# A change to a kernel

A Trainium2 kernel in Tile. Each change is traced through the code before it is run; then its result is given, and at the end why.

## The inputs

The reference program's inputs, by name, type and shape:

~~~text
x: float32 [32, 128, 56, 56]
L0_conv_dw_weight: float32 [4, 128, 128]
L0_conv_dw_bias: float32 [4, 128]
L0_conv_fc1_w: float32 [33, 128]
L0_conv_fc1_b: float32 [33]
L0_conv_fc2_w: float32 [4, 33]
L0_conv_fc2_b: float32 [4]
L0_conv_ds_weight: float32 [128, 1, 3, 3]
L0_conv_ds_bias: float32 [128]
L1_conv_coeffs: float32 [10]
L2_conv_Wq: float32 [512, 64]
L2_conv_bq: float32 [512]
L2_conv_Wk: float32 [512, 64]
L2_conv_bk: float32 [512]
L2_conv_Wv: float32 [128, 128]
L2_conv_bv: float32 [128]
L2_conv_Wp: float32 [128, 1, 3, 3]
L2_conv_bp: float32 [128]
L3_conv_norm_w: float32 [128]
L3_conv_norm_b: float32 [128]
L3_conv_in_proj_w: float32 [512, 128]
L3_conv_conv_w: float32 [256, 4]
L3_conv_conv_b: float32 [256]
L3_conv_x_proj_w: float32 [40, 256]
L3_conv_dt_proj_w: float32 [256, 8]
L3_conv_dt_proj_b: float32 [256]
L3_conv_A_log: float32 [256, 16]
L3_conv_D: float32 [256]
L3_conv_out_proj_w: float32 [128, 256]
~~~

## The kernel

This version passes the check below. Parts that the changes do not touch are left out, as marked.

~~~python
from contextlib import ExitStack, contextmanager
from functools import partial
import numpy as np
import concourse.bass as bass
import concourse.tile as tile
from concourse import mybir
from concourse.bass import ds
from concourse.masks import make_identity
from concourse._compat import with_exitstack
F32 = mybir.dt.float32
F32R = mybir.dt.float32r
AF = mybir.ActivationFunctionType
ALU = mybir.AluOpType
AX = mybir.AxisListType
P = 128
H = W = 56
L = H * W
ROWS = 8
CH = ROWS * W
NCH = L // CH
HALO = 5
PW = W + 2 * HALO
UNROLL = 6
PREP = 17.5
PACE = (1.3, 0.8, 1.0, 1.0, 1.0, 0.0, 1.6)
REST = 92
G = 32
NG = P // G
BIAS = 3 * G
KEXP = 4
HID = 33
TEMP = 34.0
DILATIONS = (1, 3, 5)
NSPL = 10
NKNOT = 14
GMIN, GMAX = -2.0, 2.0
KNOTS = ((2, 4, 6, 8), (10, 12, 1, 3), (5, 7, 9, 11))
SUMS = ((0, 0), (0, 1), (1, 1), (1, 2), (2, 0), (2, 1), (2, 2))
HEADS = 8
GRID = 8
P2 = GRID * GRID
D2 = L // HEADS
ATT_EPS = 1e-7
DI = 2
NST = 16
DTR = 8
LOW = 32
B_ROW, C_ROW = 0, 64
DT_ROWS = (16, 24)
DCONV = 4
Q = 64
NB = DI * P // Q
NPAIR = NST // 2
STEPS = NPAIR * DI
AHEAD = 2
LAG = 3
FIRST, SECOND = 8, 4
READY = 12
GN_EPS = 1e-5
LN_EPS = 1e-5
# ... lines 61 to 63 left out
    def __init__(self, engine, step, ahead):
        self.engine, self.step, self.ahead = engine, step, ahead
        self.calls, self.reads, self.writes = [], [], []
        self.cost = self.bytes = self.ready = self.due = self.load = 0.0
        self.table = None
        self.next, self.fresh = [], []
class Plan:
    HOP = {"tensor": 0.24, "vector": 0.17, "scalar": 0.13, "gpsimd": 0.1, "sync": 0.2}
    STEP = 4.5
    WINDOW = 12
    RATE, LANDING = 2e5, 1.8
    TABLE = 1.28
    NEVER = 1e18
    GATE, BUSY = 3.413, 1.27
    PATIENCE = {"tensor": 0, "scalar": 0, "gpsimd": 0, "vector": 0, "sync": 0.0}
    def __init__(self, nc, tc):
        self.nc, self.tc = nc, tc
        self.works = None
        self.tiles, self.pitch = {}, {}
        self.step, self.ahead = 0, 0
        self.group = None
        for engine in ("tensor", "vector", "scalar", "gpsimd", "sync"):
            setattr(self, engine, Engine(self, engine))
    def start(self, ahead=0):
        self.works = []
        self.at(0, ahead)
    def at(self, step, ahead=0):
        self.step, self.ahead = step, ahead
    @contextmanager
    def together(self, share=1):
        self.group = Work(None, self.step, self.ahead)
        yield
        w, self.group = self.group, None
        if self.works is not None:
            w.cost = w.cost / share + 0.1 * (share > 1)
            self.works.append(w)
# ... lines 100 to 104 left out
        w.engine = engine
# ... lines 106 to 112 left out
    def region(self, ap):
        name = ap.tensor.name
        dims = ap.ap
        if ap.space == bass.MemoryType.DRAM and name not in self.pitch:
            return None
        pitch = self.pitch.get(name, dims[0][0])
        r0, c0 = divmod(ap.offset, pitch)
        r1, c1 = r0, c0
# ... lines 121 to 126 left out
    def price(self, w, engine, method, args, kw):
# ... lines 128 to 136 left out
        elif engine == "scalar":
            if method == "activation" and args[2] in (AF.Exp, AF.Tanh, AF.Ln):
                w.table = "ln" if args[2] == AF.Ln else "exp"
            columns = sum(isinstance(kw.get(k), bass.AP) for k in ("bias", "scale"))
            w.cost += 0.06 + 8.34e-4 * n + 0.09 * columns + 0.03 * (args[1].space != bass.MemoryType.PSUM)
        elif engine == "gpsimd":
# ... lines 143 to 153 left out
    def link(self):
        seen, uses, born = {}, {}, {}
        for i, w in enumerate(self.works):
            before = set()
            for writing, regions in ((False, w.reads), (True, w.writes)):
                for r in regions:
                    if r is None:
# ... lines 161 to 199 left out
    def attempt(self, born, behind):
        works = self.works
        waits = [0] * len(works)
        for i, w in enumerate(works):
            w.ready = 0.0
            for k in w.next + behind.get(i, []):
                waits[k] += 1
        left = dict(self.uses)
# ... lines 208 to 210 left out
        for name, (pool, tag, bufs) in self.tiles.items():
            slots[pool, tag] = [0.0] * bufs
            held[pool, tag] = []
        done = [False] * len(works)
        for i, w in enumerate(works):
            if not waits[i]:
                ready[w.engine].append(i)
        out = []
        while len(out) < len(works):
# ... lines 220 to 259 left out
            for name in self.used[i]:
                left[name] -= 1
                if not left[name]:
                    t = self.tiles[name][:2]
                    slots[t].append(end + self.HOP[e])
                    held[t].remove(name)
            for k in w.next + behind.get(i, []):
                v = works[k]
                waits[k] -= 1
# ... lines 269 to 273 left out
    def run(self, at, w, loads):
        left = w.cost
        while left > 0.0:
            k = int(at / self.GATE)
            speed = 1.0 if loads.get(k - 1, 0.0) >= self.BUSY else 0.5
            stay = min((k + 1) * self.GATE + 1e-9 - at, left / speed)
            loads[k] = loads.get(k, 0.0) + stay * speed * w.load / w.cost
            at, left = at + stay, left - stay * speed
        return at
    def issue(self):
        order, works = self.order(), self.works
        self.works = None
        with self.tc.manual_schedule():
            for i in order:
                for call in works[i].calls:
                    call()
class Engine:
    def __init__(self, plan, name):
        self.plan, self.name = plan, name
    def __getattr__(self, method):
        return lambda *args, **kw: self.plan.add(self.name, method, args, kw)
class Rotation:
    def __init__(self, plan, pool, name, bufs):
        self.plan, self.pool, self.name, self.bufs = plan, pool, name, bufs
    def tile(self, shape, dtype, tag, name, bufs=None):
        kw = {} if bufs is None else {"bufs": bufs}
        t = self.pool.tile(shape, dtype, tag=tag, name=name, **kw)
        self.plan.tiles[t.tensor.name] = (self.name, tag, bufs or self.bufs)
        return t
@with_exitstack
def tile_conv_stack(ctx: ExitStack, tc: tile.TileContext, out: bass.AP, x: bass.AP, w: dict):
    nc = tc.nc
    B = x.shape[0]
    plan = Plan(nc, tc)
    def pool(name, bufs, **kw):
        return Rotation(plan, ctx.enter_context(tc.tile_pool(name=name, bufs=bufs, **kw)), name, bufs)
    const = ctx.enter_context(tc.tile_pool(name="const", bufs=1))
    small = pool("small", 2)
# ... lines 312 to 316 left out
    dramp = ctx.enter_context(tc.tile_pool(name="dramp", bufs=1, space=bass.MemoryType.DRAM))
# ... lines 318 to 321 left out
    def load(name, shape, src=None):
        t = const.tile(list(shape), F32, tag=name, name=name)
        nc.sync.dma_start(t[:], w[name] if src is None else src)
        return t
    def setup(cols, dtype=F32, name="setup"):
        return wide.tile([P, cols], dtype, tag="wide", name=name)
# ... lines 328 to 333 left out
    fc2b = load("fc2b", [P, KEXP], w["fc2b"].to_broadcast([P, KEXP]))
    wqT = load("wqT", [P2 + 1, HEADS * P2])
    wkT = load("wkT", [P2 + 1, HEADS * P2])
    wv = load("wv", [P, P])
    normw = load("normw", [P, 1])
# ... lines 339 to 345 left out
    ident = const.tile([P, P], F32, name="ident")
    make_identity(nc, ident[:])
    jmat = const.tile([P, P], F32, name="jmat")
    nc.vector.memset(jmat[:], 1.0 / P)
    ids = const.tile([P, G], F32, name="ids")
# ... lines 351 to 353 left out
    sums = const.tile([P, Q], F32, name="sums")
    nc.vector.tensor_add(sums[:], ident[:, 0:Q], ident[:, Q : 2 * Q])
    ones4 = const.tile([P, NST], F32, name="ones4")
# ... lines 357 to 359 left out
    sel = const.tile([P, NST, Q], F32R, name="sel")
    nc.vector.tensor_copy(sel[:], ones4[:].unsqueeze(2).to_broadcast([P, NST, Q]))
    low = load("low", [P, 2])
    dtT = const.tile([P, DI * P], F32R, name="dtTr")
    dtw = setup(DI * P, name="t")
    nc.sync.dma_start(dtw[:], w["dtT"])
    nc.vector.tensor_copy(dtT[:], dtw[:])
    nc.vector.scalar_tensor_tensor(dtT[:], dtT[:], low[:, 1:2], dtw[:], ALU.mult, ALU.add)
    def column(name, value):
        t = const.tile([P, 1], F32, name=name)
        nc.vector.memset(t[:], value)
        return t
    mhalf = column("mhalf", -0.5)
    one = column("one", 1.0)
    lneps = column("lneps", LN_EPS)
    tiny = column("tiny", 1e-30)
    def stacked(name, scale, bias):
        taps = const.tile([P, NG * 3], F32, name=f"{name}s")
        nc.sync.dma_start(taps[:], w[name])
        t = const.tile([P, NG, 3, G], F32, name=f"{name}T")
        for c in range(NG):
            for i in range(3):
                nc.vector.tensor_scalar(
                    t[:, c, i, :], ids[:], taps[:, 3 * c + i : 3 * c + i + 1], scale, ALU.mult, ALU.mult
                )
        if bias:
            brow = setup(P, name="g")
            nc.sync.dma_start(brow[BIAS : BIAS + 1, :], w[f"{name}b"])
            nc.vector.tensor_scalar_mul(
                t[BIAS : BIAS + 1, :, 0, :], brow[BIAS : BIAS + 1, :].rearrange("p (c j) -> p c j", c=NG), scale
            )
        return t
    dsT = stacked("ds", 0.5, True)
    wpT = stacked("wp", 1.0, False)
    wpb = load("wpb", [P, 1])
    ddiag = const.tile([P, DI, P], F32, name="ddiag")
    for db in range(DI):
        nc.vector.tensor_scalar_mul(ddiag[:, db, :], ident[:], dvec[:, db : db + 1])
    NM = NKNOT - 2
    cpad = const.tile([P, NSPL + 4], F32, name="cpad")
    nc.vector.memset(cpad[:], 0.0)
    nc.sync.dma_start(cpad[:, 2 : 2 + NSPL], w["coeffs"].to_broadcast([P, NSPL]))
    pc = small.tile([P, NM], F32, tag="pc", name="pc", bufs=1)
# ... lines 403 to 407 left out
    pa = small.tile([P, NM], F32, tag="pa", name="pa", bufs=1)
    py_ = small.tile([P, NM], F32, tag="py", name="py", bufs=1)
    p2 = small.tile([P, NM], F32, tag="p2", name="p2", bufs=1)
    p3 = small.tile([P, NM], F32, tag="p3", name="p3", bufs=1)
    nc.scalar.activation(pa[:], pc[:], AF.Abs)
    nc.scalar.activation(py_[:], pa[:], AF.Ln, bias=tiny[:, 0:1])
    nc.scalar.activation(py_[:], py_[:], AF.Exp, scale=1.0 / 3.0)
    for _ in range(3):
        nc.vector.tensor_mul(p2[:], py_[:], py_[:])
        nc.vector.tensor_mul(p3[:], p2[:], py_[:])
        nc.vector.tensor_sub(p3[:], p3[:], pa[:])
        nc.vector.tensor_scalar(p2[:], p2[:], 3.0, 1e-30, ALU.mult, ALU.add)
        nc.vector.reciprocal(p2[:], p2[:])
# ... lines 421 to 425 left out
    kneg = const.tile([P, len(KNOTS)], F32, name="kneg")
    wspl = const.tile([P, len(SUMS), G], F32, name="wspl")
    cs = small.tile([P, len(SUMS)], F32, tag="csum", name="csum", bufs=1)
    nc.vector.memset(cs[:], 0.0)
    for s, knots in enumerate(KNOTS):
        for k, m in enumerate(knots):
            rows = slice(G * k, G * k + G)
            nc.vector.memset(kneg[rows, s : s + 1], -GMIN - m * (GMAX - GMIN) / (NKNOT - 1))
            for i, (f, s1) in enumerate(SUMS):
# ... lines 435 to 438 left out
    bv1 = const.tile([P, 2], F32, name="bv1")
    nc.vector.memset(bv1[:], 1.0)
    nc.sync.dma_start(bv1[:, 0:1], w["bv"])
    winT = const.tile([P, DCONV, DI * P], F32, name="winT")
    nc.sync.dma_start(winT[:], w["convwT"].to_broadcast([P, DCONV * DI * P]).rearrange("p (k e) -> p k e", k=DCONV))
# ... lines 444 to 448 left out
    cbT = const.tile([P, DI * P], F32R, name="cbT")
# ... lines 450 to 456 left out
    onesr = const.tile([P, 1], F32R, name="onesr")
# ... lines 458 to 460 left out
    xts = [const.tile([P, L], F32, name=f"xt{k}") for k in range(3)]
    sts = [const.tile([P, NCH, 6], F32, name=f"st{k}") for k in range(2)]
    xns = [const.tile([P, CH + DCONV - 1], F32, name=f"xn{k}") for k in range(3)]
    dbls = [const.tile([P, CH], F32R, name=f"dbl{k}") for k in range(2)]
    xcs = [const.tile([P, DI, CH], F32, name=f"xc{k}") for k in range(2)]
    halves = [[const.tile([P, 2, CH], F32, name=f"{n}{k}") for k in range(2 * DI)] for n in ("delta", "du")]
    sz = const.tile([P, DI, CH], F32, name="sz")
    delta = const.tile([P, DI, CH], F32, name="delta")
    du = const.tile([P, DI, CH], F32, name="du")
    padded = [dramp.tile([P, PW * PW], F32, name=f"padded{k}") for k in range(2)]
    onesd = dramp.tile([1, NG * ROWS * PW], F32, name="onesd")
    zero = setup(HALO * PW, name="t")
    nc.vector.memset(zero[:], 0.0)
    for pd in padded:
        nc.sync.dma_start(pd[:, 0 : HALO * PW], zero[:])
        nc.sync.dma_start(pd[:, (HALO + H) * PW :], zero[:])
    ones = setup(NG * ROWS * PW // 48, name="g")
    nc.vector.memset(ones[:], 1.0)
    nc.sync.dma_start(onesd[:].rearrange("a (p f) -> (a p) f", p=48), ones[:48, :])
    ycs = [const.tile([P, ROWS, PW], F32, name=f"yc{k}") for k in range(2)]
    for yc in ycs:
        nc.vector.memset(yc[:], 0.0)
    plan.pitch = {pd[:].tensor.name: PW * PW for pd in padded} | {onesd[:].tensor.name: NG * ROWS * PW}
    nc = plan
    def psum(cols=CH, rows=P):
        t = ps_mm.tile([P, 512], F32, tag="mm", name="mm")
        return t[:rows, :cols]
    class Stats:
        def __init__(self, xt, st=None):
            self.xt, self.done = xt, 0
            self.st = small.tile([P, NCH, 6], F32, tag="st", name="st") if st is None else st
        def take(self, upto):
            while self.done < upto:
                j = self.done
                nc.vector.bn_stats(self.st[:, j, :], self.xt[:, j * CH : (j + 1) * CH])
                self.done += 1
    def group_stats(st):
        mv = small.tile([P, 2], F32, tag="mv", name="mv")
        nc.vector.bn_aggr(mv[:], st[:].rearrange("p a b -> p (a b)"))
        pm = psum(1)
        nc.tensor.matmul(pm, gmat[:], mv[:, 0:1], start=True, stop=True)
        mg = small.tile([P, 1], F32, tag="mg", name="mg")
        nc.vector.tensor_copy(mg[:], pm)
        dm = small.tile([P, 1], F32, tag="dm", name="dm")
        nc.vector.tensor_sub(dm[:], mv[:, 0:1], mg[:])
        vv = small.tile([P, 1], F32, tag="vv", name="vv")
        nc.vector.scalar_tensor_tensor(vv[:], dm[:], dm[:, 0:1], mv[:, 1:2], ALU.mult, ALU.add)
        pv = psum(1)
        nc.tensor.matmul(pv, gmat[:], vv[:], start=True, stop=True)
        ve = small.tile([P, 1], F32, tag="ve", name="ve")
        nc.vector.tensor_scalar_add(ve[:], pv, GN_EPS)
        rs = small.tile([P, 1], F32, tag="rs", name="rs")
        nc.gpsimd.tensor_tensor(rs[:], ve[:], mhalf[:], ALU.pow)
        return mg, rs, ve, dm
    def silu(dst, ps):
        t = tmp.tile([P, CH], F32, tag="v", name="t")
        nc.scalar.activation(t[:], ps, AF.Tanh)
        nc.vector.scalar_tensor_tensor(dst, t[:], 1.0, ps, ALU.add, ALU.mult)
    turn = [0]
    def store_rows(pd, r0, rows, write):
        yc = ycs[turn[0] % 2]
        turn[0] += 1
        write(yc[:, 0:rows, HALO : HALO + W])
        o = (HALO + r0) * PW
        nc.sync.dma_start(pd[:, o : o + rows * PW], yc[:, 0:rows, :].rearrange("p r c -> p (r c)"))
    def load_stack(pd, j, dil, bias):
        t = stk.tile([P, NG, ROWS * PW], F32, tag="stack", name="stack")
        with plan.together():
            for k in range(3):
                o = (HALO + j * ROWS + (k - 1) * dil) * PW
                nc.sync.dma_start(
                    t[G * k : G * k + G], pd[:, o : o + ROWS * PW].rearrange("(c p) f -> p c f", c=NG)
                )
            if bias:
                nc.sync.dma_start(t[BIAS : BIAS + 1], onesd[:].rearrange("a (c f) -> a c f", c=NG))
        return t
    def depthwise(t, dil, weights, bias):
        ps = psum()
        for i in range(3):
            rows = BIAS + 1 if bias and i == 0 else BIAS
            o = HALO + (i - 1) * dil
            with plan.together(NG):
                for c in range(NG):
                    nc.tensor.matmul(
                        ps[G * c : G * c + G, :].rearrange("p (r c) -> p r c", c=W),
                        weights[:rows, c, i, :],
                        t[:rows, c, :].rearrange("p (r c) -> p r c", c=PW)[:, :, o : o + W],
                        start=(i == 0),
                        stop=(i == 2),
                        tile_position=(0, G * c),
                    )
        return ps
    def dynamic_conv(xt, st):
        first = Stats(xt)
        for j in range(NCH):
            first.take(j + 1)
            yield 1.0
        mg, rs, _, dm = group_stats(first.st)
        yield 3.0
        pooled = small.tile([P, 1], F32, tag="pooled", name="pooled")
        nc.vector.tensor_mul(pooled[:], dm[:], rs[:])
        ph = psum(1, HID)
        nc.tensor.matmul(ph, fc1T[:], pooled[:], start=True, stop=True)
        hid = small.tile([HID, 1], F32, tag="hid", name="hid")
        nc.vector.tensor_scalar(hid[:], ph, fc1b[:, 0:1], 0.0, ALU.add, ALU.max)
        pl = psum(KEXP)
        nc.tensor.matmul(pl, hid[:].to_broadcast([HID, P]), fc2T[:], start=True, stop=True)
        att = small.tile([P, KEXP], F32, tag="att", name="att")
        nc.vector.tensor_add(att[:], pl, fc2b[:])
        mx = small.tile([P, 1], F32, tag="mx", name="mx")
# ... lines 571 to 576 left out
        attr = small.tile([P, KEXP], F32, tag="attr", name="attr")
        nc.vector.tensor_scalar_mul(attr[:], att[:], rs[:, 0:1])
        aggT = small.tile([P, P], F32, tag="aggT", name="aggT", bufs=1)
# ... lines 580 to 582 left out
        prod = small.tile([P, KEXP], F32, tag="attb", name="attb")
        nc.vector.tensor_mul(prod[:], att[:], dwb[:])
        aggb = small.tile([P, 1], F32, tag="aggb", name="aggb")
        nc.vector.tensor_reduce(aggb[:], prod[:], AX.X, ALU.add)
        pm = psum(1)
        nc.tensor.matmul(pm, aggT[:], mg[:], start=True, stop=True)
        nc.vector.tensor_sub(aggb[:], aggb[:], pm)
        yield 6.0
        pd = padded[0]
        def aggregate(j):
            ps = psum()
            nc.tensor.matmul(ps, aggT[:], xt[:, j * CH : (j + 1) * CH], start=True, stop=True)
            def write(dst):
                nc.scalar.activation(
                    dst, ps.rearrange("p (r c) -> p r c", c=W), AF.Identity, bias=aggb[:, 0:1]
                )
            store_rows(pd, j * ROWS, ROWS, write)
        for j in range(3):
            aggregate(j)
            yield 1.0
        steps = [(j, dil) for j in range(NCH) for dil in DILATIONS]
        stacks = [load_stack(pd, *steps[0], True)]
        yield 2.0
        after = Stats(xt, st)
        for i, (j, dil) in enumerate(steps):
            if dil == DILATIONS[0] and j + 3 < NCH:
                aggregate(j + 3)
                yield 1.0
            if i + 1 < len(steps):
                stacks.append(load_stack(pd, *steps[i + 1], True))
            ps = depthwise(stacks[i], dil, dsT, True)
            cols = slice(j * CH, (j + 1) * CH)
            g = tmp.tile([P, CH], F32, tag="v", name="g")
            silu(g[:], ps)
# ... lines 617 to 619 left out
            yield 3.0
        after.take(NCH)
        yield 2.0
    def spline(xt, st):
        mg, rs, ve, _ = group_stats(st)
        ab = small.tile([P, 3], F32, tag="ab", name="ab")
        kpu = (NKNOT - 1) / (GMAX - GMIN)
        nc.vector.tensor_scalar_mul(ab[:, 0:1], rs[:], -kpu)
        nc.vector.tensor_mul(ab[:, 1:2], ve[:], rs[:])
        nc.vector.tensor_scalar_mul(ab[:, 2:3], mg[:], -1.0)
        top = small.tile([P, 1], F32, tag="top", name="top")
        nc.scalar.activation(top[:], ab[:, 1:2], AF.Identity, bias=mg[:, 0:1], scale=GMAX)
        pab = psum(3 * NG)
        for c in range(NG):
            for k in range(4):
                nc.tensor.matmul(
                    pab[G * k : G * k + G, 3 * c : 3 * c + 3],
                    ident[:, G * c : G * c + G],
                    ab[:],
                    start=True,
                    stop=True,
                    tile_position=(0, G * k),
                )
        pab = pab.rearrange("p (c t) -> p c t", t=3)
        scl = small.tile([P, NG], F32, tag="scl", name="scl")
        nc.vector.tensor_copy(scl[:].unsqueeze(2), pab[:, :, 0:1])
        bia = small.tile([P, NG, 3], F32, tag="bia", name="bia")
        nc.vector.tensor_mul(
            bia[:], kneg[:].unsqueeze(1).to_broadcast([P, NG, 3]), pab[:, :, 1:2].to_broadcast([P, NG, 3])
        )
        nc.vector.tensor_add(bia[:], bia[:], pab[:, :, 2:3].to_broadcast([P, NG, 3]))
        def load_u(j):
            t = stk.tile([P, NG, ROWS * PW], F32, tag="stack", name="stack")
            with plan.together():
                for k in range(4):
                    for c in range(NG):
                        nc.sync.dma_start(
                            t[G * k : G * k + G, c, 0:CH], xt[G * c : G * c + G, j * CH : (j + 1) * CH]
                        )
            return t
        us = [load_u(0)]
        after = Stats(xt)
        yield 6.0
        for j in range(NCH):
            if j + 1 < NCH:
                us.append(load_u(j + 1))
            u = us[j]
            xs = xt[:, j * CH : (j + 1) * CH]
            hats = wide.tile([P, NG, 3, CH], F32, tag="wide", name="hats")
            for c in range(NG):
                for s in range(3):
                    nc.scalar.activation(
                        hats[:, c, s, :], u[:, c, 0:CH], AF.Abs, bias=bia[:, c, s : s + 1]
                    )
                nc.scalar.activation(hats[:, c], hats[:, c], AF.Relu, bias=one[:, 0:1], scale=scl[:, c : c + 1])
                yield 3.6
            ind = tmp.tile([P, CH], F32, tag="v", name="ind")
            nc.gpsimd.tensor_scalar(ind[:], xs, top[:, 0:1], clast, ALU.is_ge, ALU.mult)
            def combined(f):
                ps = psum()
                mine = [i for i, (f1, _) in enumerate(SUMS) if f1 == f]
                for i in mine:
                    with plan.together(NG):
                        for c in range(NG):
                            nc.tensor.matmul(
                                ps[G * c : G * c + G, :],
                                wspl[:, i, :],
                                hats[:, c, SUMS[i][1], :],
                                start=(i == mine[0]),
                                stop=(i == mine[-1]),
                                tile_position=(0, G * c),
                            )
                return ps
            ps = combined(2)
            nc.vector.tensor_add(xs, xs, ps)
            nc.gpsimd.tensor_add(xs, xs, ind[:])
            after.take(j)
            yield 2.2
            for f in range(2):
                ps = combined(f)
                sq = tmp.tile([P, CH], F32, tag="v", name="sq")
                nc.scalar.activation(sq[:], ps, AF.Square)
                cube = tmp.tile([P, CH], F32, tag="v", name="cube")
                nc.vector.tensor_mul(cube[:], sq[:], ps)
                nc.gpsimd.tensor_add(xs, xs, cube[:])
                yield 1.7
        after.take(NCH)
        return after.st
    def linear_attention(xt, st):
        mg, rs, _, _ = group_stats(st)
        nm = small.tile([P, 2], F32, tag="nm", name="nm")
        nc.vector.memset(nm[:], 0.0)
        nc.vector.tensor_scalar_mul(nm[:, 0:1], mg[:], -1.0)
        mcell = small.tile([P, 1], F32, tag="mcell", name="mcell")
        nc.vector.tensor_scalar_mul(mcell[:], mg[:], float(L) / P2)
        yield 3.0
        ws = wide.tile([P, NG, 3, CH], F32, tag="wide", name="ws")
        ws = ws[:].rearrange("p a b c -> p (a b c)")
        at = [0]
        def piece(cols, rows=P):
            at[0] += cols
            return ws[:rows, at[0] - cols : at[0]]
        s1 = piece(H * GRID)
        nc.vector.tensor_reduce(s1, xt[:].rearrange("p (a b) -> p a b", b=W // GRID), AX.X, ALU.add)
        s2 = piece(P2)
        nc.vector.tensor_reduce(
            s2.rearrange("p (a b) -> p a b", a=GRID),
            s1.rearrange("p (a r b) -> p a b r", a=GRID, b=GRID),
            AX.X,
            ALU.add,
        )
        nc.vector.tensor_scalar(s2, s2, mcell[:, 0:1], rs[:, 0:1], ALU.subtract, ALU.mult)
        pt = psum(P, P2)
        nc.tensor.transpose(pt, s2, ident[:])
        poolT = piece(P, P2 + 1)
        nc.scalar.activation(poolT[:P2, :], pt, AF.Copy, scale=float(P2) / L)
        nc.vector.memset(poolT[P2 : P2 + 1, :], 1.0)
        yield 6.0
        pk = psum(HEADS * P2)
        nc.tensor.matmul(pk, poolT, wkT[:], start=True, stop=True)
        k = piece(HEADS * P2)
        nc.scalar.activation(k, pk, AF.Relu)
        qT = piece(HEADS * P, P2)
        for g in range(2):
            pq = psum(4 * P, P2)
            for i in range(4):
                h = 4 * g + i
                nc.tensor.matmul(
                    pq[:, i * P : (i + 1) * P], wqT[:, h * P2 : (h + 1) * P2], poolT, start=True, stop=True
                )
            nc.scalar.activation(qT[:, 4 * g * P : 4 * (g + 1) * P], pq, AF.Relu)
        yield 4.0
        pw = psum(HEADS * P2)
        nc.tensor.matmul(pw, wv[:], k, start=True, stop=True)
        wk = piece(HEADS * P2)
        nc.vector.tensor_scalar_mul(wk, pw, rs[:, 0:1])
        pb = psum(2 * HEADS, P2)
        with plan.together():
            for h in range(HEADS):
                hp = slice(h * P2, (h + 1) * P2)
                nc.tensor.matmul(pb[:, 2 * h : 2 * h + 2], k[:, hp], bv1[:], start=True, stop=False)
                nc.tensor.matmul(pb[:, 2 * h : 2 * h + 2], wk[:, hp], nm[:], start=False, stop=True)
        kb = small.tile([P2, 2 * HEADS], F32, tag="kb", name="kb")
        nc.vector.tensor_copy(kb[:], pb)
        pd = psum(HEADS)
        for h in range(HEADS):
            nc.tensor.matmul(
                pd[:, h : h + 1], qT[:, h * P : (h + 1) * P], kb[:, 2 * h + 1 : 2 * h + 2], start=True, stop=True
            )
        rden = small.tile([P, HEADS], F32, tag="rden", name="rden")
        nc.vector.tensor_scalar_add(rden[:], pd, ATT_EPS)
        nc.vector.reciprocal(rden[:], rden[:])
        yield 6.0
        img = padded[1]
        kxs = [piece(D2, P2) for _ in range(2)]
        after = Stats(xt)
        stacks = []
        def head(h):
            px = psum(D2, P2)
            nc.tensor.matmul(
                px, wk[:, h * P2 : (h + 1) * P2], xt[:, h * D2 : (h + 1) * D2], start=True, stop=True
            )
            kx = kxs[h % 2]
            nc.scalar.activation(kx, px, AF.Identity, bias=kb[:, 2 * h : 2 * h + 1])
            pa = psum(D2)
            nc.tensor.matmul(pa, qT[:, h * P : (h + 1) * P], kx, start=True, stop=True)
            def write(dst):
                nc.scalar.activation(
                    dst, pa.rearrange("p (r c) -> p r c", c=W), AF.Copy, scale=rden[:, h : h + 1]
                )
            store_rows(img, h * (D2 // W), D2 // W, write)
        def conv(j):
            if j + 1 < NCH:
                stacks.append(load_stack(img, j + 1, 1, False))
            cols = slice(j * CH, (j + 1) * CH)
            ps = depthwise(stacks[j], 1, wpT, False)
            nc.vector.scalar_tensor_tensor(xt[:, cols], ps, wpb[:, 0:1], xt[:, cols], ALU.add, ALU.add)
            after.take(j + 1)
        for h in range(HEADS):
            head(h)
            yield 2.0
            if h == 2:
                stacks.append(load_stack(img, 0, 1, False))
            if h >= 3:
                conv(h - 3)
                yield 3.0
        for j in range(HEADS - 3, NCH):
            conv(j)
            yield 3.0
        return after.st
    def norm_weights(st, ctr, cb):
        mg, rs, _, _ = group_stats(st)
        nc.vector.tensor_scalar(ctr[:], ident[:], 1.0 / P, rs[:, 0:1], ALU.subtract, ALU.mult)
        pm = psum(1)
        nc.tensor.matmul(pm, ctr[:], mg[:], start=True, stop=True)
        nc.vector.tensor_scalar_mul(cb[:], pm, -1.0)
    def layer_norm(xt, xn, j, norm, before=None, other=None):
        if norm is None:
            nc.scalar.activation(other, other, AF.Ln, bias=one[:, 0:1])
            return
        ctr, cb = norm
        pm = psum()
        nc.tensor.matmul(pm, ctr[:], xt[:, j * CH : (j + 1) * CH], start=True, stop=True)
        sq = tmp.tile([P, CH], F32, tag="v", name="sq")
        nc.scalar.activation(sq[:], pm, AF.Square, bias=cb[:, 0:1])
        cen = tmp.tile([P, CH], F32, tag="v", name="cen")
        nc.scalar.activation(cen[:], pm, AF.Identity, bias=cb[:, 0:1])
        pv = psum()
        nc.tensor.matmul(pv, jmat[:], sq[:], start=True, stop=True)
        rstd = tmp.tile([P, CH], F32, tag="v", name="rstd")
        with plan.together():
            nc.scalar.activation(rstd[:], pv, AF.Ln, bias=lneps[:, 0:1])
            if other is not None:
                nc.scalar.activation(other, other, AF.Ln, bias=one[:, 0:1])
        nc.scalar.activation(rstd[:], rstd[:], AF.Exp, scale=-0.5)
        nc.gpsimd.tensor_mul(rstd[:], cen[:], rstd[:])
        if before is None:
            nc.gpsimd.memset(xn[:, : DCONV - 1], 0.0)
        else:
            nc.gpsimd.tensor_copy(xn[:, : DCONV - 1], before[:, CH:])
        nc.gpsimd.tensor_scalar(xn[:, DCONV - 1 :], rstd[:], normw[:, 0:1], normb[:, 0:1], ALU.mult, ALU.add)
    def gate(xn):
        for db in range(DI):
            ps = psum()
            nc.tensor.matmul(
                ps, wzT[:, db * P : (db + 1) * P], xn[:, DCONV - 1 :], start=True, stop=True
            )
            silu(sz[:, db, :], ps)
            yield 0.8
    def ssm_inputs(xt, k, norm):
        dbl, xc = dbls[k % 2], xcs[k % 2]
        j, xn = k % NCH, xns[k % 3]
        for db in range(DI):
            ch = slice(db * P, (db + 1) * P)
            ps = psum()
            for i in range(DCONV):
                nc.tensor.matmul(ps, winT[:, i, ch], xn[:, i : i + CH], start=(i == 0), stop=False)
            nc.tensor.matmul(ps, cbT[:, ch], onesr[:].to_broadcast([P, CH]), start=False, stop=True)
            silu(xc[:, db, :], ps)
            yield 3.3
        ps = psum()
        for db in range(DI):
            nc.tensor.matmul(ps, xprojT[:, db, :], xc[:, db, :], start=(db == 0), stop=(db == DI - 1))
        nc.scalar.copy(dbl[:], ps)
        nc.vector.scalar_tensor_tensor(dbl[:], dbl[:], low[:, 0:1], ps, ALU.mult, ALU.add)
        yield 1.7
        for db in range(DI):
            ps = psum()
            nc.tensor.matmul(ps, dtT[:, db * P : (db + 1) * P], dbl[:], start=True, stop=True)
            nc.scalar.activation(du[:, db, :], ps, AF.Abs, bias=dtb[:, db : db + 1])
            nc.vector.tensor_scalar(delta[:, db, :], ps, dtb[:, db : db + 1], 0.0, ALU.add, ALU.max)
            yield 0.8
        nc.scalar.activation(du[:], du[:], AF.Exp, scale=-1.0)
        layer_norm(xt, xns[(k + 1) % 3], j + 1, norm if j + 1 < NCH else None, xn, du[:])
        nc.gpsimd.tensor_add(delta[:], delta[:], du[:])
        nc.gpsimd.tensor_mul(du[:], delta[:], xc[:])
        yield 4.0
        for db in range(DI):
            for src, dst in zip((delta, du), halves):
                dst = dst[DI * (k % 2) + db]
                for s in range(2):
                    for r in range(2):
                        nc.sync.dma_start(dst[Q * s : Q * s + Q, r, :], src[Q * r : Q * r + Q, db, :])
        yield 1.0
    class Scan:
        def __init__(self, xt, dst, last, k):
            self.xt, self.dst, self.last, self.j, self.k = xt, dst, last, k % NCH, k
            self.dbl, self.xc = dbls[k % 2], xcs[k % 2]
            self.cbs, self.pbs, self.das, self.hcs, self.pys = {}, {}, {}, {}, {}
        def half(self, n):
            return (h[DI * (self.k % 2) + n % DI] for h in halves)
        def both(self, ps, row, p):
            rows = slice(row, row + 2 * LOW)
            pair = sel[rows, 2 * p : 2 * p + 2, :].rearrange("p a b -> p (a b)")
            nc.tensor.matmul(ps, pair, self.dbl[rows, :], start=True, stop=True)
        def c_rows(self, n):
            p, db = divmod(n, DI)
            if db == 0:
                ps = psum()
                self.both(ps, C_ROW, p)
                self.cbs[p] = cbp.tile([P, CH], F32, tag="cb", name="cb")
                nc.scalar.copy(self.cbs[p][:], ps)
        def b_rows(self, n):
            p, db = divmod(n, DI)
            if db == 0:
                self.pbs[p] = ps_bc.tile([P, 512], F32, tag="bc", name="pb")[:, :CH]
                self.both(self.pbs[p], B_ROW, p)
        def decay(self, n):
            p, db = divmod(n, DI)
            delta, _ = self.half(n)
            self.das[n] = [ps_da.tile([P, 512], F32, tag="da", name="da")[:, :CH] for i in range(2)]
            for i in range(2):
                b = 2 * db + i
                nc.scalar.activation(self.das[n][i], delta[:, i, :], AF.Exp, scale=amat[:, b, p : p + 1])
        def state(self, n):
            _, du = self.half(n)
            da = self.das.pop(n)
            h = ssm.tile([P, 2, CH], F32, tag="h", name="h", bufs=3)
            nc.vector.tensor_mul(h[:], du[:], self.pbs[n // DI].unsqueeze(1).to_broadcast([P, 2, CH]))
            for i in range(2):
                nc.vector.tensor_tensor_scan(
                    h[:, i, :],
                    da[i],
                    h[:, i, :],
                    0.0 if self.j == 0 else self.last[:, n, i : i + 1],
                    ALU.mult,
                    ALU.add,
                )
            self.h = h
        def products(self, n):
            h = self.h
            if self.j < NCH - 1:
                nc.scalar.copy(self.last[:, n, :], h[:, :, CH - 1])
            hc = ssm.tile([P, 2, CH], F32, tag="hc", name="hc", bufs=2)
            nc.gpsimd.tensor_mul(hc[:], h[:], self.cbs[n // DI][:].unsqueeze(1).to_broadcast([P, 2, CH]))
            self.hcs[n] = hc
        def add(self, n):
            p, db = divmod(n, DI)
            if p == 0:
                self.pys[db] = ps_y.tile([P, 512], F32, tag="y", name="y")[:, :CH]
                nc.tensor.matmul(self.pys[db], ddiag[:, db, :], self.xc[:, db, :], start=True, stop=False)
            hc = self.hcs.pop(n)
            with plan.together(2):
                for i in range(2):
                    nc.tensor.matmul(
                        self.pys[db][Q * i : Q * i + Q, :],
                        sums[:],
                        hc[:, i, :],
                        start=False,
                        stop=(p == NPAIR - 1),
                        tile_position=(0, Q * i),
                    )
            if p == NPAIR - 1:
                nc.vector.tensor_mul(sz[:, db, :], sz[:, db, :], self.pys[db])
            if n == STEPS - 1:
                cols = slice(self.j * CH, (self.j + 1) * CH)
                ps = psum()
                for d in range(DI):
                    nc.tensor.matmul(ps, outT[:, d, :], sz[:, d, :], start=(d == 0), stop=(d == DI - 1))
                nc.vector.tensor_add(self.xt[:, cols], self.xt[:, cols], ps)
        def store(self, n):
            if n == STEPS - 1:
                cols = slice(self.j * CH, (self.j + 1) * CH)
                nc.sync.dma_start(self.dst[:, cols], self.xt[:, cols])
    def first_layer(src, b):
        xt = xts[b % 3]
        for j in range(NCH):
            nc.sync.dma_start(xt[:, j * CH : (j + 1) * CH], src[:, j * CH : (j + 1) * CH])
        yield from dynamic_conv(xt, sts[b % 2])
    def until_scan(b):
        xt = xts[b % 3]
        st = yield from spline(xt, sts[b % 2])
        st = yield from linear_attention(xt, st)
        norm = carried[b % 2]
        norm_weights(st, *norm)
        yield 5.0
        layer_norm(xt, xns[b * NCH % 3], 0, norm)
        yield 5.0
    def first_inputs(b):
        return ssm_inputs(xts[b % 3], b * NCH, carried[b % 2])
    carried = [
        (const.tile([P, P], F32, name=f"ctr{k}"), const.tile([P, 1], F32, name=f"cb{k}")) for k in range(2)
    ]
    class Pieces:
        def __init__(self, gen, total=1.0, steps=1, pace=(1.0,) * NCH):
            self.gen, self.taken = gen, 0.0
            upto = [0.0]
            for i in range(steps):
                upto.append(upto[-1] + pace[i // STEPS])
            self.upto = [total * u / upto[-1] for u in upto[1:]]
        def step(self, i):
            while self.gen is not None and self.taken < self.upto[min(i, len(self.upto) - 1)]:
                self.next()
        def next(self):
            try:
                self.taken += next(self.gen)
            except StopIteration:
                self.gen = None
        def finish(self, plan=None, beside=None):
            start = beside and beside.taken - self.taken / 2
            while self.gen is not None:
                if plan is not None:
                    plan.at(plan.step + 1)
                self.next()
                while beside and beside.gen is not None and beside.taken - start < self.taken / 2:
                    beside.next()
            return self.taken
# ... lines 1007 to 1009 left out
    def images(first, count, ahead):
        def image(v, b):
            return v[:, ds(first + b, 1), :].squeeze(1)
        scans = {}
        def new_last():
            return small.tile([P, STEPS, 2], F32, tag="last", name="last")
        def at(g, what):
            if 0 <= g < count * NCH * STEPS:
                getattr(scans[g // STEPS], what)(g % STEPS)
        plan.start(FIRST)
        for b in range(count):
            xt = xts[b % 3]
            steps = (NCH - 1) * STEPS + READY
            more = b + 1 < count or ahead
            rest = Pieces(until_scan(b + 1) if more else None, totals[1], REST)
            layer0 = Pieces(first_layer(image(xv, b + 2), b + 2) if b + 2 < count or ahead else None, totals[0], steps, PACE)
            for j in range(NCH):
                k = b * NCH + j
                if k == 0:
                    last = new_last()
# ... lines 1030 to 1035 left out
                following = None
                if j + 1 < NCH:
                    following = ssm_inputs(xt, k + 1, carried[b % 2])
                elif more:
# ... lines 1040 to 1042 left out
                for n in range(STEPS):
                    g = k * STEPS + n
                    plan.at(g)
                    if n == 0 and j == NCH - 1:
                        rest.finish()
                    if n == READY:
                        following.finish()
                        gates.finish()
                        if j == NCH - 1:
                            layer0.finish()
                        if k + 1 < count * NCH:
                            nb, nj = divmod(k + 1, NCH)
                            if nj == 0:
                                last = new_last()
# ... lines 1057 to 1071 left out
                    if j * STEPS + n > LAG:
                        layer0.step(j * STEPS + n)
        end = count * NCH * STEPS
        for g in range(end - LAG + 1, end):
            at(g, "add")
# ... lines 1077 to 1085 left out
    plan.issue()
    with tc.For_i(0, B - 2, unroll) as i:
        images(i, unroll, True)
    images(B - 2, 2, False)
def _layout(a):
    c = np.ascontiguousarray
    group = np.kron(np.eye(P // 4, dtype=np.float32), np.full((4, 4), 0.25, np.float32))
    def halves(v):
        return c(np.moveaxis(v.reshape((DI, P) + v.shape[1:]), 0, 1))
    def pairs(v):
        return c(v.reshape(NB, Q, NPAIR, 2).transpose(3, 1, 0, 2).reshape(P, NB, NPAIR))
    def padded(v, rows, cols):
        return c(np.pad(v, ((0, rows - v.shape[0]), (0, cols - v.shape[1]))))
    def biased(v, b):
        return c(np.concatenate([v.T, b[None, :]], 0))
    def stacked(v):
        m = np.zeros((4, G, NG, 3), np.float32)
        m[:3] = v.reshape(NG, G, 3, 3).transpose(2, 1, 0, 3)
        return m.reshape(P, NG * 3)
    def xproj_columns(v):
        m = np.zeros((DI * P, P), np.float32)
        for h in (0, LOW):
            for r in DT_ROWS:
                m[:, h + r : h + r + DTR] = v[:, :DTR]
            m[:, h + B_ROW : h + B_ROW + NST] = v[:, DTR : DTR + NST]
            m[:, h + C_ROW : h + C_ROW + NST] = v[:, DTR + NST :]
        return m
    def dt_rows(v):
        m = np.zeros((P, DI * P), np.float32)
        for h in (0, LOW):
            for r in DT_ROWS:
                m[h + r : h + r + DTR] = v
        return m
    def low_rows():
        m = np.zeros((P, 2), np.float32)
        for h in (0, 2 * LOW):
            m[h + LOW : h + 2 * LOW, 0] = -1.0
        for h in (0, LOW):
            m[h + DT_ROWS[1] : h + DT_ROWS[1] + DTR, 1] = -1.0
        return m
    return {
# ... lines 1127 to 1135 left out
        "coeffs": a["L1_conv_coeffs"].reshape(1, NSPL),
        "wqT": biased(a["L2_conv_Wq"], a["L2_conv_bq"]),
        "wkT": biased(a["L2_conv_Wk"], a["L2_conv_bk"]),
        "wv": a["L2_conv_Wv"],
# ... lines 1140 to 1149 left out
        "dtT": dt_rows(a["L3_conv_dt_proj_w"].T),
        "low": low_rows(),
        "dtb": halves(a["L3_conv_dt_proj_b"]),
        "alog": pairs(a["L3_conv_A_log"]),
# ... lines 1154 to 1156 left out
def kernel(**inputs):
# ... lines 1158 to 1161 left out
    B = x.shape[0]
    arrays = {"x_dram": x.reshape(B, P, L)}
    for k, v in _layout(a).items():
        arrays[f"{k}_dram"] = v
    nc = bacc.Bacc("TRN2", target_bir_lowering=False, num_devices=1)
    aps = {
        k: nc.dram_tensor(k, v.shape, mybir.dt.from_np(v.dtype), kind="ExternalInput").ap() for k, v in arrays.items()
    }
    out = nc.dram_tensor("out_dram", (B, P, L), F32, kind="ExternalOutput").ap()
    w = {k[: -len("_dram")]: v for k, v in aps.items()}
    with tile.TileContext(nc) as tc:
        tile_conv_stack(tc, out, w.pop("x"), w)
    r = run_bass_kernel_spmd(nc, [arrays], core_ids=[0])
    return r.results[0]["out_dram"].reshape(x.shape)
~~~

## The check

Each version is built for the chip and then run in the instruction-level simulator with its race detector on. The run must end, and the outputs must be finite and agree with the reference within bounds. A version can fail by a data race, a semaphore race, a deadlock, NaN or inf, wrong values, a read of memory that it has not written, or a refusal by the build. The simulator fills memory that was never written with NaN and refuses most reads of bytes that still belong to an earlier tile. Tile gives a tile its slot at its first write; tiles of one tag take their slots in the order in which the code first writes them, while other ready work may be reordered; a deadlock over slots is found when the kernel is built. The race detector takes semaphore waits and drains, with what follows from them, as order. Queue order serves between TensorE's matmuls and transposes, except in the row-tile case below; on another engine it does not order a compute instruction's write after an earlier compute instruction's read, whatever the distance. It also counts as data races, when nothing orders them, two engines on one PSUM bank and 32-partition quadrant, reads included; two matmuls from different row tiles of one tiling mode into one bank and quadrant; and two Pool instructions in which different Q7 cores both read or both write the same 16 partitions, the cores being counted from each operand's start partition. A wait on an engine's compute instruction covers its earlier compute instructions. Most reads of SBUF or PSUM bytes last written under another tensor's name are refused, padding included.

## Change 1, to the kernel above

~~~diff
--- before.py
+++ after.py
@@ -739,55 +739,75 @@
         nc.tensor.matmul(pk, poolT, wkT[:], start=True, stop=True)
         k = piece(HEADS * P2)
         nc.scalar.activation(k, pk, AF.Relu)
-        qT = piece(HEADS * P, P2)
-        for g in range(2):
-            pq = psum(4 * P, P2)
-            for i in range(4):
-                h = 4 * g + i
-                nc.tensor.matmul(
-                    pq[:, i * P : (i + 1) * P], wqT[:, h * P2 : (h + 1) * P2], poolT, start=True, stop=True
-                )
-            nc.scalar.activation(qT[:, 4 * g * P : 4 * (g + 1) * P], pq, AF.Relu)
+        low = [slice(P2 * (h % 2), P2 * (h % 2) + P2) for h in range(HEADS)]
+        of = [slice(h // 2 * P, h // 2 * P + P) for h in range(HEADS)]
+        qT = piece(HEADS // 2 * P)
+        pq = psum(HEADS // 2 * P)
+        for h in range(HEADS):
+            nc.tensor.matmul(
+                pq[low[h], of[h]],
+                wqT[:, h * P2 : (h + 1) * P2],
+                poolT,
+                start=True,
+                stop=True,
+                tile_position=(0, low[h].start),
+            )
+        nc.scalar.activation(qT, pq, AF.Relu)
         yield 4.0
         pw = psum(HEADS * P2)
         nc.tensor.matmul(pw, wv[:], k, start=True, stop=True)
         wk = piece(HEADS * P2)
         nc.vector.tensor_scalar_mul(wk, pw, rs[:, 0:1])
-        pb = psum(2 * HEADS, P2)
+        pb = psum(HEADS)
         with plan.together():
             for h in range(HEADS):
                 hp = slice(h * P2, (h + 1) * P2)
-                nc.tensor.matmul(pb[:, 2 * h : 2 * h + 2], k[:, hp], bv1[:], start=True, stop=False)
-                nc.tensor.matmul(pb[:, 2 * h : 2 * h + 2], wk[:, hp], nm[:], start=False, stop=True)
-        kb = small.tile([P2, 2 * HEADS], F32, tag="kb", name="kb")
+                dst = pb[low[h], h // 2 * 2 : h // 2 * 2 + 2]
+                at_h = (0, low[h].start)
+                nc.tensor.matmul(dst, k[:, hp], bv1[:], start=True, stop=False, tile_position=at_h)
+                nc.tensor.matmul(dst, wk[:, hp], nm[:], start=False, stop=True, tile_position=at_h)
+        kb = small.tile([P, HEADS], F32, tag="kb", name="kb")
         nc.vector.tensor_copy(kb[:], pb)
         pd = psum(HEADS)
         for h in range(HEADS):
             nc.tensor.matmul(
-                pd[:, h : h + 1], qT[:, h * P : (h + 1) * P], kb[:, 2 * h + 1 : 2 * h + 2], start=True, stop=True
+                pd[:, h : h + 1],
+                qT[low[h], of[h]],
+                kb[low[h], h // 2 * 2 + 1 : h // 2 * 2 + 2],
+                start=True,
+                stop=True,
             )
         rden = small.tile([P, HEADS], F32, tag="rden", name="rden")
         nc.vector.tensor_scalar_add(rden[:], pd, ATT_EPS)
         nc.vector.reciprocal(rden[:], rden[:])
         yield 6.0
         img = padded[1]
-        kxs = [piece(D2, P2) for _ in range(2)]
+        kxs = [piece(D2) for _ in range(2)]
         after = Stats(xt)
         stacks = []
-        def head(h):
-            px = psum(D2, P2)
-            nc.tensor.matmul(
-                px, wk[:, h * P2 : (h + 1) * P2], xt[:, h * D2 : (h + 1) * D2], start=True, stop=True
-            )
-            kx = kxs[h % 2]
-            nc.scalar.activation(kx, px, AF.Identity, bias=kb[:, 2 * h : 2 * h + 1])
-            pa = psum(D2)
-            nc.tensor.matmul(pa, qT[:, h * P : (h + 1) * P], kx, start=True, stop=True)
-            def write(dst):
-                nc.scalar.activation(
-                    dst, pa.rearrange("p (r c) -> p r c", c=W), AF.Copy, scale=rden[:, h : h + 1]
-                )
-            store_rows(img, h * (D2 // W), D2 // W, write)
+        def heads(q):
+            px = psum(D2)
+            both = (2 * q, 2 * q + 1)
+            with plan.together(2):
+                for h in both:
+                    nc.tensor.matmul(
+                        px[low[h], :],
+                        wk[:, h * P2 : (h + 1) * P2],
+                        xt[:, h * D2 : (h + 1) * D2],
+                        start=True,
+                        stop=True,
+                        tile_position=(0, low[h].start),
+                    )
+            kx = kxs[q % 2]
+            nc.scalar.activation(kx, px, AF.Identity, bias=kb[:, 2 * q : 2 * q + 1])
+            for h in both:
+                pa = psum(D2)
+                nc.tensor.matmul(pa, qT[low[h], of[h]], kx[low[h], :], start=True, stop=True)
+                def write(dst):
+                    nc.scalar.activation(
+                        dst, pa.rearrange("p (r c) -> p r c", c=W), AF.Copy, scale=rden[:, h : h + 1]
+                    )
+                store_rows(img, h * (D2 // W), D2 // W, write)
         def conv(j):
             if j + 1 < NCH:
                 stacks.append(load_stack(img, j + 1, 1, False))
@@ -795,17 +815,14 @@
             ps = depthwise(stacks[j], 1, wpT, False)
             nc.vector.scalar_tensor_tensor(xt[:, cols], ps, wpb[:, 0:1], xt[:, cols], ALU.add, ALU.add)
             after.take(j + 1)
-        for h in range(HEADS):
-            head(h)
-            yield 2.0
-            if h == 2:
+        for q in range(HEADS // 2):
+            heads(q)
+            yield 3.5
+            if q == 1:
                 stacks.append(load_stack(img, 0, 1, False))
-            if h >= 3:
-                conv(h - 3)
+            for j in {1: (0,), 2: (1, 2), 3: range(3, NCH)}.get(q, ()):
+                conv(j)
                 yield 3.0
-        for j in range(HEADS - 3, NCH):
-            conv(j)
-            yield 3.0
         return after.st
     def norm_weights(st, ctr, cb):
         mg, rs, _, _ = group_stats(st)
~~~

### Trace

1. The diff, all inside `linear_attention`.
- Hunk 1a: new lists `low` (even h: partitions 0:64, odd h: 64:128) and `of` (columns h//2·128). `qT` becomes [128, 512] in `ws`; one `pq` PSUM tile (tag "mm") takes eight matmuls with `tile_position=(0, low[h].start)`; one Relu.
- Hunk 1b: `pb` becomes [128, 8], written per half; `kb` becomes [128, 8].
- Hunk 1c: the `pd` matmuls read `qT[low[h], of[h]]` and `kb[low[h], ...]`; the output stays `pd[:, h : h + 1]`.
- Hunk 1d: `kxs` pieces get 128 rows; `head` becomes `heads(q)`, with a shared `px`, one Identity, one `pa` per head.
- Hunk 2: the interleaving of `heads`, `load_stack` and `conv`; yields.

2. The name `low`. It is assigned inside `linear_attention`, so it is local there. `ssm_inputs` still reads the outer tile `low[:, 0:1]`. `heads` closes over the local list. No clash.

3. Space in `ws`. It holds NG·3·CH = 4·3·448 = 5376 columns. Pieces: s1 448, s2 64, poolT 128, k 512, qT 512, wk 512, kxs 2·392 = 784. The sum is 2960, against 3472 before. It fits. `kb` is 32 bytes per partition.

4. `pq`. `poolT` is [65, 128], `wqT[:, h*64:(h+1)*64]` is [65, 64], so K = 65, M = 64, N = 128. h=0 writes partitions 0:64, columns 0:128. h=1 writes 64:128, columns 0:128. h=4 writes 0:64, 256:384. h=7 writes 64:128, 384:512. All 128×512 elements are written before the Relu, in one 2 KiB bank. Both inputs start at partition 0, so the row position is 0 for all, and the column position equals the output's start partition. Every matmul has `start=True, stop=True`; a later start clears bits and leaves data. These are column tiles of one row position, which may share a bank. Closed.

5. `pb`. Could a start clear an open group's bits? h=0: start into 0:64, columns 0:2, then the accumulate. h=1: the same on 64:128. h=2: start into 0:64, columns 2:4, after h=0's group has ended. The pairs sit in one `plan.together()` block, whose calls are issued in written order by `for call in works[i].calls`. h=7 writes 64:128, columns 6:8. All of [128, 8] is written before `nc.vector.tensor_copy(kb[:], pb)`. K = 128 from partition 0. Column 2q holds the bias of head 2q (upper half: 2q+1), column 2q+1 the sum of k. Sound.

6. `pd`. The operands by trip:
- h=0: `qT[0:64, 0:128]`, `kb[0:64, 1:2]`, output `pd[0:128, 0:1]`.
- h=1: `qT[64:128, 0:128]`, `kb[64:128, 1:2]`, output `pd[0:128, 1:2]`.
- h=4: `qT[0:64, 256:384]`, `kb[0:64, 5:6]`, column 4.
- h=7: `qT[64:128, 384:512]`, `kb[64:128, 7:8]`, column 7.

The indices pick the right head each time. K = 64, M = 128 for all eight, so they share one tiling mode. The Trainium skill ("TensorE: Matmul & The Clock Gate") states that the row position must match where `lhsT` and `rhs` start in SBUF. Even heads therefore run on the row tile at 0, odd heads on the row tile at 64. Before the change all eight started at partition 0.

7. Do the two row tiles meet in one bank and quadrant? `pd = psum(HEADS)` is a single tile: `ps_mm.tile([P, 512], F32, tag="mm", name="mm")`, one bank. Each matmul has M = 128 and writes all four quadrants. The columns differ, but the Trainium skill ("PSUM — Partial Sum Buffer") says different row tiles cannot access one bank at the same time and leaves the synchronisation to software; it records silently wrong sums at one or two columns per matmul, and these have one.

8. Does anything order h=0 against h=1? Both are TensorE instructions, and Tile gives two of those queue order only, which the check does not accept across row tiles. h=1 depends on the Relu that writes `qT` and the copy that writes `kb`; both precede h=0 as well and neither follows from it. The only reader of `pd` is `nc.vector.tensor_scalar_add(rden[:], pd, ATT_EPS)`, after all eight. No other engine touches `pd` between them. The eight are separate works; `order` and `link` are partly left out, so other matmuls may fall between them. An order would need an intervening wait that follows from the earlier matmul's completion. Any issue order has at least one change of row tile, the written order has seven, and no printed line puts such a wait at any of them. This is a data race on the `pd` bank.

9. Legality of the calls without `tile_position`. The `pd` and `pa` matmuls of odd heads pass operands at partition 64 and no position. The required position is (64, 0): both inputs start at 64, the output at 0, all allowed values. How the builder fills in an omitted position the Trainium skill does not say; a refusal stays a lesser possibility that no printed line establishes.

10. `heads(q)`. `px` [128, 392] gets head 2q on 0:64 and head 2q+1 on 64:128, K = 128, column tiles at 0 and 64; fully written before the Identity. The bias `kb[:, 2q : 2q+1]` matches step 5 on both halves. `kx` alternates kxs[0], [1], [0], [1]. Each `pa = psum(D2)` is a fresh tile, so the row tiles at 0 and 64 get either different banks or a slot released after ScalarE's read. `write` is called at once inside `store_rows`, so `pa` and `h` bind to the current trip.

11. Halo rows. Stack j reads image rows 8j−1 to 8j+8; `heads(q)` completes rows up to 14q+13. After q=1 (row 27): stack 0, then `conv(0)` loads stack 1 (row 16). After q=2 (row 41): `conv(1)` loads stack 2 (row 24), `conv(2)` stack 3 (row 32). After q=3: stacks 4 to 6. Every row is stored first.

12. In-place `xt`. Does `conv` overwrite columns a later head reads? `conv(0)` writes 0:448, while q=2 reads from 4·392 = 1568. `conv(2)` ends at 1344, q=3 reads from 2352. No overlap.

13. Yields. The sum was 16 + 21 = 37 and is now 14 + 21 = 35. How `totals` is formed is left out; `rest.finish()` drains the generator either way.

14. Weighing. Shapes, coverage, accumulation groups and halo order hold. The one fault is step 8: matmuls from row tiles 0 and 64 writing the single `pd` bank on all quadrants with queue order alone, reached in the first `linear_attention`. The build should accept the kernel, and the race detector should stop the run at those matmuls before values are compared.

Verdict before the run: it fails with a data race (chance of passing: 6 in 100).

### Result

The version failed with a data race.

~~~text
PsumBankConflict: PSUM bank conflict (core 0): PE WRITE(mm_666) and the earlier PE WRITE(mm_666) both use PSUM bank 0, partitions 0-31, and nothing orders them: the earlier instruction is PE instruction #762 and engine PE is only synchronized with PE instructions through #759. PSUM collision: two Tensor Engine matmuls from different row tiles (stationary operands at SBUF partitions 0 and 64, tiling mode 64x128) write the same PSUM bank quadrant (partitions 0-127 and 0-127) without ordering. The PE array runs different row tiles of one tiling mode concurrently; on trn2 this is NRT error 1004 (PSUM_COLLISION) at 4 or more fp32 columns per matmul and silently wrong sums at 1-2 columns.
Prior Instruction I-2223 :  PE Matmult wait:S[DVE_49]>=291 out=[dt.float32@mm_666_set:[[512, 128], [1, 1]]] in=[dt.float32@kb_665_set+1:[[8, 64], [1, 1]], dt.float32@ws_651_set+1152:[[5376, 64], [1, 128]]] start_tensor_calc=True stop_tensor_calc=True tile_size=(64, 128) tile_position=(0, 0) 
Current Instruction I-2225 :  PE Matmult out=[dt.float32@mm_666_set+1:[[512, 128], [1, 1]]] in=[dt.float32@kb_665_set+513:[[8, 64], [1, 1]], dt.float32@ws_651_set+345216:[[5376, 64], [1, 128]]] start_tensor_calc=True stop_tensor_calc=True tile_size=(64, 128) tile_position=(64, 0) 
~~~

## Trying a fix

Steps 6 to 8 found this. The message's `mm_666` is the single `pd` tile: I-2223 is head 0 at tile position (0, 0), I-2225 head 1 at (64, 0), with PE synchronized only through #759 against prior #762. A repair must give each row tile its own `pd`.

~~~diff
--- before.py
+++ after.py
@@ -769,15 +769,17 @@
         kb = small.tile([P, HEADS], F32, tag="kb", name="kb")
         nc.vector.tensor_copy(kb[:], pb)
-        pd = psum(HEADS)
-        for h in range(HEADS):
-            nc.tensor.matmul(
-                pd[:, h : h + 1],
-                qT[low[h], of[h]],
-                kb[low[h], h // 2 * 2 + 1 : h // 2 * 2 + 2],
-                start=True,
-                stop=True,
-            )
         rden = small.tile([P, HEADS], F32, tag="rden", name="rden")
-        nc.vector.tensor_scalar_add(rden[:], pd, ATT_EPS)
+        half = HEADS // 2
+        for s in range(2):
+            pd = psum(half)
+            for h in range(s, HEADS, 2):
+                nc.tensor.matmul(
+                    pd[:, h // 2 : h // 2 + 1],
+                    qT[low[h], of[h]],
+                    kb[low[h], h // 2 * 2 + 1 : h // 2 * 2 + 2],
+                    start=True,
+                    stop=True,
+                )
+            nc.vector.tensor_scalar_add(rden[:, half * s : half * s + half], pd, ATT_EPS)
         nc.vector.reciprocal(rden[:], rden[:])
         yield 6.0
@@ -806,5 +808,8 @@
                 def write(dst):
                     nc.scalar.activation(
-                        dst, pa.rearrange("p (r c) -> p r c", c=W), AF.Copy, scale=rden[:, h : h + 1]
+                        dst,
+                        pa.rearrange("p (r c) -> p r c", c=W),
+                        AF.Copy,
+                        scale=rden[:, half * (h % 2) + h // 2 : half * (h % 2) + h // 2 + 1],
                     )
                 store_rows(img, h * (D2 // W), D2 // W, write)
~~~

Each `pd` now receives four matmuls from one row tile. Live tiles have separate banks, and reuse of a slot waits for the VectorE read, so no bank sees both row tiles unordered. `rden` holds even heads in columns 0 to 3 and odd heads in 4 to 7, and `heads` reads them so. One more "mm" tile is allocated, but each is drained before the next is written in code order, which keeps the slot risk small. The `pa` tiles are already separate; values untested so far are the remaining risk. Chance of passing: 88 in 100.

The patched version passed the check.

The run confirms that the race on the `pd` bank is gone and that the `rden` columns are read back correctly; the patched version was not run on a chip. It cures the fault: each row tile has its own `pd`, with no order forced between the two row tiles beyond slot reuse. The try's word "must" is too strong, since a wait between the matmuls of the two row tiles would also have removed the race. The price is one more "mm" tile and a second `tensor_scalar_add`. The printed code shows no other place to mend.

## Why change 1 failed

The rule, from the message and the Trainium skill ("PSUM — Partial Sum Buffer") alike: matmuls from different row tiles of one tiling mode must not write one PSUM bank and quadrant unordered. In the original kernel all eight heads' operands started at partition 0, one row tile, where queue order suffices. A chip would be harmed: these matmuls write one column each, where the skill page records silently wrong sums (not run here).

The trace in hindsight. Steps 6 to 8 decided it, and the message confirms them. Step 8 rested partly on the left-out `order` and `link`; the message settles it for the pair it names, since it finds PE synchronized only through #759 when I-2225 follows #762. Step 9's doubt is settled too: the build accepted the omitted position and emitted `tile_position=(64, 0)`. Step 13 left the forming of `totals` unseen. Steps 10 to 12 concern `heads` and `conv`, which the patched version keeps except for the column of `rden` that each head reads, and it passes.

To carry over. When a change makes matmul operands start at different partitions of SBUF, list for every consuming matmul its operands' start partition and its output's PSUM tile and quadrants. Matmuls from different row tiles of one tiling mode that would write one bank and quadrant need separate PSUM tiles, or a wait or an explicit drain between them; disjoint columns do not help.
